# A change to a kernel

A Trainium2 kernel in raw Bass. Each change is traced through the code before it is run; then its result is given, and at the end why.

## The inputs

From the reference program:

~~~python
kernel_name = 'mk_decoder_postln_d1_seqx_r4_7a6ce6'
~~~

The reference program's inputs, by name, type and shape:

~~~text
x: float32 [4, 512, 256]
ctx_1024: float32 [4, 512, 256]
L0_attn_Wq: float32 [256, 256]
L0_attn_bq: float32 [256]
L0_attn_Wk: float32 [256, 256]
L0_attn_bk: float32 [256]
L0_attn_Wv: float32 [256, 256]
L0_attn_bv: float32 [256]
L0_attn_Wo: float32 [256, 256]
L0_attn_bo: float32 [256]
L0_xattn_Wq: float32 [256, 256]
L0_xattn_bq: float32 [256]
L0_xattn_Wk: float32 [256, 256]
L0_xattn_bk: float32 [256]
L0_xattn_Wv: float32 [256, 256]
L0_xattn_bv: float32 [256]
L0_xattn_Wo: float32 [256, 256]
L0_xattn_bo: float32 [256]
L0_ffn_gate_w: float32 [256, 8]
L0_ffn_gate_b: float32 [8]
L0_ffn_w1: float32 [8, 256, 1024]
L0_ffn_b1: float32 [8, 1024]
L0_ffn_w2: float32 [8, 1024, 256]
L0_ffn_b2: float32 [8, 256]
L0_ffn_ws1: float32 [256, 1024]
L0_ffn_bs1: float32 [1024]
L0_ffn_ws2: float32 [1024, 256]
L0_ffn_bs2: float32 [256]
~~~

## The kernel

This version passes the check below. Parts that the changes do not touch are left out, as marked.

~~~python
from contextlib import ExitStack
import concourse.bass as bass
from concourse import mybir
F = mybir.dt.float32
FR = mybir.dt.float32r
I32 = mybir.dt.int32
ACT = mybir.ActivationFunctionType
ALU = mybir.AluOpType
AX = mybir.AxisListType.X
P = 128
B, S, D = 4, 512, 256
T = B * S
NT = S // P
KD = D // P
# ... lines 15 to 28 left out
CT = 2 * P
CHUNKS = T // CT
# ... lines 31 to 36 stand in the diff
PAIRS = HALF // 2
STACK_DMAS = 3 + 2 * 3
def side_blocks(i):
    return [n for n in (i - 1, i + 1) if 0 <= n < NT]
def build(nc, x_d, xT_d, cT_d, w_d, brow_d, bcol_d, gate_w_d, gate_b_d,
          w1_d, b1T_d, w2_d, b2_d, ws1_d, bs1T_d, ws2_d, bs2_d, out_d):
    ctx = ExitStack()
    with ctx:
# ... lines 45 to 52 left out
        X = sb("X", [P, B * NT, D])
# ... lines 54 to 56 left out
        brow = sb("brow", [P, 3, D])
# ... lines 58 to 60 left out
        stats = sb("stats", [P, NT, 6])
        mv = sb("mv", [P, NT, 2])
        rstd = sb("rstd", [P, NT])
# ... lines 64 to 74 left out
        c_s = sb("c_s", [P, 2, KD, S], FR, att)
# ... lines 76 to 83 left out
        c_raw = sb("c_raw", [P, KD, S], F, att)
        v_wait = c_raw[:, :, :].rearrange("p k t -> p (k t)").rearrange("p (n d) -> p n d", n=NT)
        res = sb("res", [P, 2, NT, D], F, att)
# ... lines 87 to 135 left out
        R = {n: sb("r_" + n, [P, B * NT, E], F, mo) for n in
             ("t0", "oh1", "oh2", "lg2", "mask", "c0", "c1", "pos")}
# ... lines 138 to 156 left out
        sb("kept", [P, EW], F, fin)
# ... lines 158 to 161 left out
        fo = sb("fo", [P, B, NT, D], F, fin)
        fin.close()
# ... lines 164 to 170 stand in the diff
          g_ps g_out lg_ps lg_out lgT_ps lgT_out
          ws_in we_in eb_in r_step r_exp r_exp_in r_ps table_ready slots_ready
# ... lines 173 to 175 left out
          """.split()
# ... lines 177 to 182 left out
        def mm3(pe, out, lhs, rhs, first=True, last=True, check=False):
            for n, (a, b) in enumerate(PARTS):
# ... lines 185 to 188 left out
        def _(sp):
# ... lines 190 to 193 left out
            sp.dma_start(brow[:, :, :], brow_d.partition_broadcast(P)).then_inc(s["b_in"], 16)
# ... lines 195 to 198 left out
            for b in range(B):
                sp.dma_start(X[:, NT * b:NT * b + NT, :],
                             x_d[b * S:(b + 1) * S, :].rearrange("(n p) d -> p n d", p=P)).then_inc(s["x_in"], 16)
            sp.dma_start(c_raw[:, :, :], cT_d[:, 0:S].rearrange("(k p) t -> p k t", p=P)).then_inc(s["c_raw_in"], 16)
            sp.wait_ge(s["pad_set"], 4)
            sp.dma_start(slot_rows[:, 0:D].rearrange("(i p) d -> p i d", p=P),
                         attn[:, 0:1, :].broadcast_to([P, TILES, D])).then_inc(s["pad_out"], 16)
            sp.dma_start(slot_rows[:, D:].rearrange("(i p) d -> p i d", p=P), pad_end[:, :, :]).then_inc(s["pad_out"], 16)
            def rows_away(b, h):
                sp.wait_ge(s["qk2_lo"], 4 * b + 2 * h + 1)
                sp.dma_start(k_rows[h].rearrange("l p t -> p l t"), k_s[:, h, :, :].bitcast(F)).then_inc(k_away[h], 16)
                sp.wait_ge(s["qk2_lo"], 4 * b + 2 * h + 2)
# ... lines 211 to 228 left out
            def body(b, first, last):
# ... lines 230 to 247 left out
                if not last:
                    sp.wait_ge(s["v_set"], b + 1)
                    sp.dma_start(c_raw[:, :, :], cT_d[:, bass.ts(nb, S)].rearrange("(k p) t -> p k t", p=P))\
                        .then_inc(s["c_raw_in"], 16)
# ... lines 252 to 255 left out
            sp.wait_ge(s["w1_ps"], 2 * B)
# ... lines 257 to 261 left out
            sp.wait_ge(s["lgT_out"], B)
            sp.wait_ge(s["x_kept"], 2 * B)
# ... lines 264 to 281 left out
            def rows_ahead(i, q):
                t = 2 * i + q
                sp.wait_ge(s["xT_ps"], t + 1)
                sp.dma_start(xs[:, q, :], slot_rows[bass.ts(t + 2, P), 0:D]).then_inc(xs_in[q], 16)
# ... lines 286 to 309 left out
        def _(pool):
            def split(dst, src, free, hi, lo, n):
                for sem_, value in free:
                    pool.wait_ge(s[sem_], value)
                nc.gpsimd.tensor_tensor(dst[:, 0, :, :], src[:, :, :], zero[:, :, :].broadcast_to([P, KD, S]), ALU.add)\
                    .then_inc(s[hi], 1)
                pool.wait_ge(s[hi], n + 1)
                nc.gpsimd.tensor_tensor(dst[:, 1, :, :], src[:, :, :], dst[:, 0, :, :].bitcast(F), ALU.subtract)\
                    .then_inc(s[lo], 1)
            nc.gpsimd.memset(zero[:, :, :], 0.0).then_inc(s["zeroed"], 1)
            pool.wait_ge(s["zeroed"], 1)
# ... lines 321 to 340 left out
            for i in range(4):
                pool.wait_ge(s["wsplit_hi"], i + 1)
                nc.gpsimd.tensor_tensor(W_s[1][:, i, 1, :, :], raw2[:, i, :, :],
                                        W_s[1][:, i, 0, :, :].bitcast(F), ALU.subtract).then_inc(s["wsplit"], 1)
# ... lines 345 to 347 left out
            for b in range(B):
                Xb = X[:, NT * b:NT * b + NT, :]
                nc.gpsimd.tensor_tensor(Xb, Xb, brow[:, 0:1, :].broadcast_to([P, NT, D]), ALU.add)\
# ... lines 351 to 356 left out
            nc.gpsimd.memset(v_aug[:, :, :, DH:DH + 1], 1.0).then_inc(s["masks"], 1)
# ... lines 358 to 371 stand in the diff
                if not first:
                    pool.wait_ge(s["pv_done"], 8 * 2 * b)
                pool.wait_ge(s["v2_out"], 2 * b + 2)
                nc.gpsimd.tensor_tensor(v_aug[:, :, :, 0:DH], v_wait.rearrange("p n (h d) -> p n h d", d=DH),
# ... lines 376 to 398 stand in the diff
            nc.gpsimd.memset(ones[:, :], 1.0).then_inc(s["consts2"], 1)
# ... lines 400 to 418 left out
            nc.gpsimd.tensor_tensor(ws_s[:, 1, KD * HID:], ws[:, KD * HID:], ws_s[:, 0, KD * HID:].bitcast(F),
                                    ALU.subtract).then_inc(s["ws2_lo"], 1)
# ... lines 421 to 423 left out
            def scatter(v, q, first):
# ... lines 425 to 427 left out
                nc.gpsimd.tensor_copy(stage[:, q, :, 0:D], X[:, bass.ds(t, 1), :].broadcast_to([P, 2, D]))
# ... lines 429 to 445 left out
            for b in range(B):
                Xb = X[:, NT * b:NT * b + NT, :]
                nc.gpsimd.tensor_tensor(Xb, Xb, shared_y[:, NT * b:NT * b + NT, :], ALU.add).then_inc(s["x_sum"], 1)
            pool.wait_ge(s["meta_in"], 16)
            def rows_out(t, q):
                pool.wait_ge(s["y_out"], t + 1)
                nc.gpsimd.tensor_copy(yidx[:, q, :], meta[:, bass.ds(t, 1), 0]).then_inc(s["y_idx"], 1)
# ... lines 453 to 462 left out
            for b in range(B):
                if b + 1 < B:
                    y = yl[:, b + 1, :, 0, :]
                    pool.wait_ge(yl_in[b + 1], 16)
                    nc.gpsimd.tensor_tensor(y, y, X[:, NT * (b + 1):NT * (b + 2), :], ALU.add).then_inc(s["f_x"], 1)
# ... lines 468 to 470 left out
        def _(act):
            def copy(out, in_, name):
                nc.scalar.activation(out, in_, ACT.Copy).then_inc(s[name], 1)
            def copy_bias(out, in_, bias, name):
                nc.scalar.activation(out, in_, ACT.Identity, bias=bias).then_inc(s[name], 1)
            def glue_and_attention1(g, n):
                if g is not None:
                    act.wait_ge(s["cb_out"], 2 * g + 1)
                    local_weight(2 * g + 1, 1)
                if n is not None:
                    for j in range(4):
                        act.wait_ge(s["qk1_ps"], 4 * n + j + 1)
                        copy_bias((q1_s, c_s)[j // 2][:, 0, j % 2, :], ps[:, 4 + j, :],
                                  bcol[:, j // 2, j % 2:j % 2 + 1], "qk1_hi")
                    for j in range(2):
                        act.wait_ge(s["v1_ps"], 2 * n + j + 1)
                        copy(v_s[:, 0, 2 * j:2 * j + 2, :], ps[:, j, :].rearrange("p (n d) -> p n d", n=2), "v1_hi")
                if g is not None:
                    act.wait_ge(s["at_ps"], g + 1)
                    copy(a_s[:, 0, :, :], ps[:, 2:4, :], "at_hi")
                def expo(i):
                    act.wait_ge(s["s1_max"], NT * n + i + 1)
                    w = (i + 1) * P
                    nc.scalar.activation(probs[:, i, 0:w], ps[:, 4 + i, 0:w], ACT.Exp, bias=nmax[:, i:i + 1],
                                         accum_out=den[:, 0, i:i + 1]).then_inc(s["s1_exp"], 1)
                def turned(i):
                    act.wait_ge(s["pt_ps"], NT * n + i + 1)
                    at = i * (i + 1) // 2
                    copy(pT_s[:, 0, at:at + i + 1, :],
                         ps[:, PT_BANK[i], 0:(i + 1) * P].rearrange("p (j q) -> p j q", q=P), "pt_hi")
                if n is not None:
                    expo(0)
                    expo(1)
                    turned(0)
                    expo(2)
                    turned(1)
                    expo(3)
                    turned(2)
                    turned(3)
            def gate_rows(g, bank):
                act.wait_ge(s["g_ps"], g + 1)
                copy(x2T, ps[:, bank:bank + 2, :], "g_out")
            def project2(b, first, g):
                act.wait_ge(s["x1_ps"], b + 1)
                copy(a_s[:, 0, :, :], ps[:, 4:6, :], "x1_hi")
                if not first:
                    for h in range(2):
                        act.wait_ge(k_away[h], 16 * b)
                        act.wait_ge(q_away[h], 16 * b)
# ... lines 520 to 531 stand in the diff
                        m, i = u // 2, (u // 2) % NT
                        w = 2 * P * len(side_blocks(i))
                        bank = 2 if a is None and u % 2 else 4
                        at = 2 * UNITS * c + 2 * u
                        act.wait_ge(s["b_ps"], at + 1)
                        if m >= 2:
                            act.wait_ge(s["pv_done"], 8 * c + m - 1)
                        nc.scalar.activation(pT[:, m % 2, u % 2, 0:2 * P], ps[:, bank, 256:512], ACT.Exp, scale=SCALE2)\
                            .then_inc(s["b_exp"], 1)
                        act.wait_ge(s["b_ps"], at + 2)
                        nc.scalar.activation(pT[:, m % 2, u % 2, 2 * P:2 * P + w], ps[:, bank + 1, 0:w], ACT.Exp,
                                             scale=SCALE2).then_inc(s["b_exp"], 1)
                        if u == 9:
                            out_local(c, 0)
                    out_local(c, 1)
                if a is not None:
                    if free:
                        act.wait_ge(s["aug_in"], 64 * a)
                    act.wait_ge(s["augT_ps"], a + 1)
                    copy(augT[:, :], ps[0:4 * HALF, 2, :], "augT_out")
            def out_local(c, g):
                act.wait_ge(s["pv_done"], 8 * c + 4 * g + 4)
                copy(oT[:, g, 0, :], ps[:, 6, :], "oc_out")
            def local_weight(c, h):
                nc.scalar.activation(wloc[:, :, :], dloc[:, h, :, :], ACT.Exp, scale=-SCALE2).then_inc(s["w_exp"], 1)
            def body(b, first, last):
                half(2 * b, None if first else 2 * b - 1, not first)
                glue_and_attention1(None if first else b - 1, None if last else b + 1)
                half(2 * b + 1, 2 * b, True)
                if not first:
                    act.wait_ge(s["cb_out"], 2 * b)
                local_weight(2 * b, 0)
# ... lines 564 to 570 stand in the diff
            project2(0, True, None)
            body(0, True, False)
# ... lines 573 to 575 left out
            half(None, 2 * B - 1, True)
            glue_and_attention1(B - 1, None)
            gate_rows(B - 1, 2)
            def x_rows(c):
                nc.scalar.activation(xs[:, :, :], X[:, bass.ds(2 * c, 2), :], ACT.Copy).then_inc(s["sx_out"], 1)
            def x_turned(c, first=False):
# ... lines 582 to 584 left out
                copy(xT_full[:, :, :], ps[:, 7, :].rearrange("p (k t) -> p k t", k=KD), "sxT_out")
            def shared_gelu(c, first=False):
                for j in range(NH // 2):
# ... lines 588 to 590 left out
                    for i in range(2):
                        last = nc.scalar.activation(h_full[:, 2 * j + i, :], ps[:, j, i * CT:(i + 1) * CT], ACT.Gelu,
                                                    bias=b1T[:, 2 * j + i:2 * j + i + 1])
                    last.then_inc(s["sh_out"], 1)
            act.wait_ge(s["lgT_out"], B)
            act.wait_ge(s["x_kept"], 2 * B)
# ... lines 597 to 653 left out
            for b in range(B):
                act.wait_ge(s["f_bias"], b + 1)
                for n in range(NT):
                    last = nc.scalar.activation(fo[:, b, n, :], fo[:, b, n, :], ACT.Identity,
                                                scale=rstd_f[:, b, n:n + 1], bias=bias_f[:, b, n:n + 1])
                last.then_inc(s["f_out"], 1)
        @block.vector
        def _(dve):
            def lo_of(out, full, hi, name):
                nc.vector.tensor_tensor(out, full, hi.bitcast(F), ALU.subtract).then_inc(s[name], 1)
            def lo_of_bias(out, full, bias, hi, name):
                nc.vector.scalar_tensor_tensor(out=out, in0=full, scalar=bias, in1=hi.bitcast(F),
                                               op0=ALU.add, op1=ALU.subtract).then_inc(s[name], 1)
# ... lines 667 to 669 left out
            for i, scale in enumerate((SCALE1, 1.0)):
                nc.vector.tensor_scalar(qk_hi[:, i, :], qk[:, i, :], scale, None, ALU.mult).then_inc(s["w1_hi"], 1)
            for i, scale in enumerate((SCALE1, 1.0)):
                dve.wait_ge(s["w1_hi"], i + 1)
                nc.vector.scalar_tensor_tensor(out=W_s[0][:, i, 1, :, :].rearrange("p k n -> p (k n)"), in0=qk[:, i, :],
                                               scalar=scale, in1=qk_hi[:, i, :].bitcast(F),
                                               op0=ALU.mult, op1=ALU.subtract).then_inc(s["w1_lo"], 1)
            dve.wait_ge(s["b_in"], 64)
            nc.vector.tensor_scalar(bcol[:, 0, :], bcol[:, 0, :], SCALE1, None, ALU.mult).then_inc(s["bq_set"], 1)
# ... lines 679 to 681 left out
            dve.wait_ge(s["w1_hi"], 3)
            lo_of(W_s[0][:, 2, 1, :, :].rearrange("p k n -> p (k n)"), ps[:, 0, :], vo_hi, "w1_lo")
# ... lines 684 to 695 stand in the diff
                    last = nc.vector.bn_aggr(mv[:, n, :], stats[:, n, :])
# ... lines 697 to 708 stand in the diff
                    last = nc.vector.tensor_tensor(res[:, 1, 2 * j:2 * j + 2, :],
                                                   ps[:, 2 + j, :].rearrange("p (n d) -> p n d", n=2),
                                                   X[:, bass.ds(NT * b + 2 * j, 2), :], ALU.add)
                last.then_inc(s["ln_res"], 1)
            def residual1(b):
                dve.wait_ge(s["p1_den"], b + 1)
                for i in range(NT):
                    if i % 2 == 0:
                        dve.wait_ge(s["w1_ps"], 2 * b + i // 2 + 1)
                    last = nc.vector.scalar_tensor_tensor(
# ... lines 719 to 725 stand in the diff
                if n is not None:
                    for j in range(4):
                        dve.wait_ge(s["qk1_hi"], 4 * n + j + 1)
                        t = (q1_s, c_s)[j // 2]
# ... lines 730 to 742 left out
                def turned(i):
                    dve.wait_ge(s["pt_hi"], NT * n + i + 1)
                    at = i * (i + 1) // 2
                    lo_of(pT_s[:, 1, at:at + i + 1, :],
                          ps[:, PT_BANK[i], 0:(i + 1) * P].rearrange("p (j q) -> p j q", q=P),
                          pT_s[:, 0, at:at + i + 1, :], "pt_lo")
                if n is not None:
                    maximum(0)
                    maximum(1)
                    maximum(2)
                    turned(0)
# ... lines 754 to 760 stand in the diff
                    turned(3)
                    dve.wait_ge(s["s1_exp"], NT * n + NT)
# ... lines 763 to 772 stand in the diff
                nc.vector.tensor_scalar(lgT, ps[:, bank, 0:P], gate_b[:, 0:1], None, ALU.add).then_inc(s["lg_out"], 1)
            def gates(b, bank):
                dve.wait_ge(s["lgT_ps"], b + 1)
                nc.vector.tensor_copy(logits[:, bass.ts(b, NT), :],
                                      ps[:, bank, P:2 * P].rearrange("p (n e) -> p n e", e=32)[:, :, 0:E]).then_inc(s["lgT_out"], 1)
            def project2(b, g, c):
                dve.wait_ge(s["x1_hi"], b + 1)
                lo_of(a_s[:, 1, :, :], ps[:, 4:6, :], a_s[:, 0, :, :], "x1_lo")
# ... lines 781 to 798 stand in the diff
                        k0, nb = max(n - 1, 0), 3 if 0 < n < NT - 1 else 2
                        r0 = k0 - n + 1
                        dve.wait_ge(s["a_ps"], UNITS * a + u + 1)
# ... lines 802 to 812 stand in the diff
                    dve.wait_ge(s["a_red"], UNITS * a + UNITS)
                    nc.vector.tensor_reduce(ncross[:, :, :], mx[:, :, :, :], AX, ALU.min).then_inc(s["aug_step"], 1)
                    dve.wait_ge(s["aug_step"], at + 1)
                    nc.vector.tensor_tensor(dloc[:, h, :, :], mx[:, :, :, 1], ncross[:, :, :], ALU.subtract)
                    nc.vector.tensor_copy(aug[:, :, 0, :], ncross[:, :, :]).then_inc(s["aug_step"], 1)
                    dve.wait_ge(s["aug_step"], at + 2)
                    nc.vector.tensor_tensor(aug[:, :, 1, :], ncross[:, :, :], aug[:, :, 0, :].bitcast(F), ALU.subtract)
                    nc.vector.tensor_copy(aug[:, :, 2, :], dloc[:, h, :, :]).then_inc(s["aug_step"], 1)
                    dve.wait_ge(s["aug_step"], at + 3)
                    nc.vector.tensor_tensor(aug[:, :, 3, :], dloc[:, h, :, :], aug[:, :, 2, :].bitcast(F), ALU.subtract)\
                        .then_inc(s["aug_ready"], 1)
                elif c is not None:
                    out_cross(c, 0)
                if c is not None:
                    out_cross(c, 1)
            def combine(c, h):
# ... lines 829 to 842 left out
                link(nc.vector.tensor_tensor(cw[:, 0, :, :], wloc[:, :, :], l_loc, ALU.mult))
                link(nc.vector.tensor_tensor(cw[:, 1, :, :], cw[:, 0, :, :], l_side, ALU.add))
                link(nc.vector.reciprocal(cw[:, 2, :, :], cw[:, 1, :, :]))
                link(nc.vector.tensor_tensor(cw[:, 0, :, :], wloc[:, :, :], cw[:, 2, :, :], ALU.mult))
                nc.vector.tensor_tensor(cmb[:, :, :, :], part(1, 0, DH),
                                        cw[:, 2, :, :].unsqueeze(3).broadcast_to([P, NT, HALF, DH]), ALU.mult)
                link(nc.vector.tensor_tensor(cw[:, 1, :, :], cw[:, 0, :, :], cw[:, 3, :, :], ALU.add))
                av = attn[:, :, h * P:(h + 1) * P].rearrange("p n (j d) -> p n j d", d=DH)
                link(nc.vector.tensor_tensor(av, part(0, 0, DH),
                                             cw[:, 1, :, :].unsqueeze(3).broadcast_to([P, NT, HALF, DH]), ALU.mult))
# ... lines 853 to 869 stand in the diff
            with dve.Fori(1, B - 1) as b:
# ... lines 871 to 879 stand in the diff
            def link(ins):
# ... lines 881 to 883 left out
            def bc(x):
                return x[:, :].unsqueeze(2).broadcast_to([P, B * NT, E])
# ... lines 886 to 903 left out
            def y_out(c):
                dve.wait_ge(s["sy_ps"], c + 1)
                nc.vector.tensor_tensor(shared_y[:, bass.ds(2 * c, 2), :], ps[:, 4:6, 0:D],
                                        b2b[:, 0:1, :].broadcast_to([P, 2, D]), ALU.add).then_inc(s["sy_out"], 1)
            dve.wait_ge(s["lgT_out"], B)
# ... lines 909 to 913 left out
            dve.wait_ge(s["lgT_out"], B)
# ... lines 915 to 923 left out
            tt(r1["e2"][:, :], r1["m2"][:, :], r1["m1"][:, :], ALU.subtract).then_inc(s["r_exp_in"], 1)
            tt(R["mask"][:, :, :], R["oh1"][:, :, :], R["oh2"][:, :, :], ALU.add).then_inc(s["r_exp_in"], 1)
# ... lines 926 to 1000 left out
            def sums(b):
# ... lines 1002 to 1009 left out
                nc.vector.tensor_tensor(fo[:, b, :, :], yl[:, b, :, 0, :], yl[:, b, :, 1, :], ALU.add).then_inc(s["f_step"], 1)
# ... lines 1011 to 1019 left out
                nc.vector.tensor_scalar(var_f[:, b, :], mean_f[:, b, :, 1], EPS, None, ALU.add).then_inc(s["f_var"], 1)
            def bias(b):
                dve.wait_ge(s["f_pow"], b + 1)
                nc.vector.scalar_tensor_tensor(out=bias_f[:, b, :], in0=mean_f[:, b, :, 0], scalar=-1.0,
                                               in1=rstd_f[:, b, :], op0=ALU.mult, op1=ALU.mult).then_inc(s["f_bias"], 1)
            sums(0)
            for b in range(1, B):
                sums(b)
                bias(b - 1)
            bias(B - 1)
        @block.tensor
        def _(pe):
            def keep_clock(n, w=None, bank=5):
                w = W_s[1][:, 0, 0, :, :].rearrange("p k n -> p (k n)") if w is None else w
                for _ in range(n):
                    nc.tensor.matmul(ps[:, bank, :], w[:, 0:P], w, start=True, stop=True)
            def turn(bank, src, name):
                for n in range(NT):
                    for k in range(KD):
                        m = nc.tensor.transpose(ps[:, bank + k, n * P:(n + 1) * P], src(n)[:, k * P:(k + 1) * P], ident[:, :])
                m.then_inc(s[name], 1)
            def rows_of_res(slot):
                return lambda n: res[:, slot, n, :]
            def rows_of(bank, src, w, i, name):
                for n in range(NT):
                    for k in range(KD):
                        m = mm3(pe, ps[:, bank + n // 2, (n % 2) * D:(n % 2 + 1) * D],
                                lambda l: src[:, l, k, n * P:(n + 1) * P], lambda l: w[:, i, l, k, :],
# ... lines 1048 to 1054 stand in the diff
                    if n is None:
                        keep_clock(WARM)
                if n is not None:
                    if isinstance(n, int) and n == 0:
# ... lines 1059 to 1065 left out
                        for k in range(KD):
                            m = nc.tensor.matmul(ps[:, 1, 0:D], bcol[:, 2, k:k + 1].broadcast_to([P, P]),
# ... lines 1068 to 1078 left out
                if n is not None:
# ... lines 1080 to 1082 left out
                    rows_of(0, a_s, w, 2, "v1_ps")
# ... lines 1084 to 1087 left out
                if n is not None:
# ... lines 1089 to 1091 left out
                    for i in range(NT):
                        wd = max(i + 1, 2) * P
                        for k in range(KD):
                            m = mm3(pe, ps[:, 4 + i, 0:wd], lambda l: q1_s[:, l, k, i * P:(i + 1) * P],
                                    lambda l: c_s[:, l, k, 0:wd], k == 0, k == KD - 1)
                        nc.tensor.matmul(ps[:, 4 + i, i * P:(i + 1) * P], mask_s[:, 0, :], mask_s[:, 1, :],
                                         start=False, stop=True, skip_group_check=True).then_inc(s["s1_ps"], 1)
                if g is not None:
                    pe.wait_ge(s["at_lo"], g + 1)
                    rows_of(2, a_s, W_s[1], 3, "w2_ps")
                    if n is None:
                        keep_clock(WARM)
                if n is not None:
                    pe.wait_ge(s["v1_lo"], 2 * n + 2)
                    for i in range(NT):
# ... lines 1107 to 1110 left out
                        m.then_inc(s["pt_ps"], 1)
                    for i in range(NT):
                        pe.wait_ge(s["pt_lo"], NT * n + i + 1)
                        for j in range(i + 1):
                            m = mm3(pe, ps[:, i // 2, (i % 2) * D:(i % 2 + 1) * D],
                                    lambda l: pT_s[:, l, i * (i + 1) // 2 + j, :], lambda l: v_s[:, l, j, :], j == 0, j == i)
                        if i % 2:
# ... lines 1118 to 1127 stand in the diff
                    for n in range(NT):
                        m = nc.tensor.matmul(ps[32 * n:32 * n + E, bank, 0:P], gate_w[:, k, :], x2T[:, k, n * P:(n + 1) * P],
                                             start=k == 0, stop=k == KD - 1, skip_group_check=True)
                m.then_inc(s["lg_ps"], 1)
# ... lines 1132 to 1148 stand in the diff
                    if j == 1:
                        pe.wait_ge(s["x1_lo"], b + 1)
                    if j >= 2:
                        pe.wait_ge(s["qk2_lo"], 4 * b + j - 1)
                    src = (c_s, a_s)[j % 2]
                    for k in range(KD):
# ... lines 1155 to 1172 stand in the diff
                    if i == 0 and (full or g):
                        pe.wait_ge(s["oc_out"], 2 * c + g)
                    for j in range(4):
                        nc.tensor.matmul(ps[32 * j:32 * j + 32, 6, i * P:(i + 1) * P],
                                         v_aug[:, i, hc * HALF + 4 * g + j, :],
                                         pT[:, m % 2, j // 2, (j % 2) * P:(j % 2 + 1) * P],
                                         start=True, stop=True, skip_group_check=True)
                def pv_sides(m):
# ... lines 1181 to 1183 left out
                    if i == 0 and (full or g):
                        pe.wait_ge(s["os_out"], 2 * c + g)
                    w = len(sides) * P
                    for j in range(4):
                        out = ps[32 * j:32 * j + 32, 7, :].rearrange("p (n q) -> p n q", q=P)[:, sides[0]:sides[-1] + 1:2, :]
                        last = nc.tensor.matmul(
                            out, v_aug[:, i, hc * HALF + 4 * g + j, :],
# ... lines 1191 to 1193 left out
                if c is not None:
                    pe.wait_ge(s["k_ones"], 1)
                    pe.wait_ge(s["aug_in"], 64 * (c + 1))
                for u in range(UNITS):
                    if a is not None:
                        p, n = u // NT, u % NT
                        k0, nb = max(n - 1, 0), 3 if 0 < n < NT - 1 else 2
                        if u == 0:
                            pe.wait_ge(stacked[ha], 16 * STACK_DMAS * (b + 1))
                        if u >= 2:
                            pe.wait_ge(s["a_red"], UNITS * a + u - 1)
                        for j in range(2):
                            m = nc.tensor.matmul(ps[:, 2 * (u % 2) + j, 0:nb * P],
                                                 q_stack[0:96, ha * HALF + 2 * p + j, n * P:(n + 1) * P],
                                                 k_stack[0:96, ha * (HALF // 2) + p, k0 * P:(k0 + nb) * P],
                                                 start=True, stop=True)
                        m.then_inc(s["a_ps"], 1)
                    if c is not None:
                        g, i, p = u // 8, (u // 2) % NT, hc * (HALF // 2) + 2 * (u // 8) + u % 2
# ... lines 1213 to 1220 stand in the diff
                        qv = q_stack[:, 2 * p:2 * p + 2, :]
                        nc.tensor.matmul(ps[:, bank, 256:512].rearrange("p (h q) -> p h q", h=2),
# ... lines 1223 to 1227 left out
                        nc.tensor.matmul(ps[:, bank + 1, 0:w].rearrange("p (h n q) -> p h n q", h=2, q=P),
# ... lines 1229 to 1242 left out
            def turn_out(c):
                pe.wait_ge(s["oc_out"], 2 * c + 2)
                pe.wait_ge(s["os_out"], 2 * c + 2)
                for n in range(NT):
                    for k in range(2):
                        for g in range(2):
                            m = nc.tensor.transpose(ps[:, n, (2 * k + g) * P:(2 * k + g + 1) * P],
# ... lines 1250 to 1284 stand in the diff
            def turn_chunk(c, first=False):
# ... lines 1286 to 1450 left out
~~~

## The check

Each version is built for the chip and then run in the instruction-level simulator with its race detector on. The run must end, and the outputs must be finite and agree with the reference within bounds. A version can fail by a data race, a semaphore race, a deadlock, NaN or inf, wrong values, a read of memory that it has not written, or a refusal by the build. The simulator fills memory that was never written with NaN and refuses most reads of bytes that still belong to an earlier tile. The race detector takes semaphore waits and drains, with what follows from them, as order. Queue order serves between TensorE's matmuls and transposes, except in the row-tile case below; on another engine it does not order a compute instruction's write after an earlier compute instruction's read, whatever the distance. It also counts as data races, when nothing orders them, two engines on one PSUM bank and 32-partition quadrant, reads included; two matmuls from different row tiles of one tiling mode into one bank and quadrant; and two Pool instructions in which different Q7 cores both read or both write the same 16 partitions, the cores being counted from each operand's start partition. A wait on an engine's compute instruction covers its earlier compute instructions. Most reads of SBUF or PSUM bytes last written under another tensor's name are refused, padding included.

## Change 1, to the kernel above

~~~diff
--- before.py
+++ after.py
@@ -31,6 +31,8 @@
 EARLY = 4
 WARM = 24
 WARM_B = 16
+WARM_Q = 10
+WARM_G = 5
 WARM_E = 20
 ROW = D + 2
 PARTS = ((0, 0), (0, 1), (1, 0))
@@ -164,7 +166,7 @@
         ps = ctx.enter_context(nc.psum_tensor("ps", [P, 8, 512], F))
         names = """x_in w1_in w2_in w1_hi w1_lo wvo_ps bvo_ps bvo bq_set b_in x_raw_in c_raw_in wsplit wsplit_hi consts consts2 masks xbo pad_set pad_out
           xa_hi xa_lo qk1_ps qk1_hi qk1_lo v1_ps v1_hi v1_lo s1_ps s1_max s1_exp p1_den
-          pt_ps pt_hi pt_lo w1_ps ln_res ln_step ln_pow ln_out x_kept zeroed k_ones
+          pt_ps pt_hi pt_lo w1_ps ln_res ln_step ln_pow x1_out x2_sub x2_out x_kept zeroed k_ones
           x1_ps x1_hi x1_lo ctx_hi ctx_lo qk2_ps qk2_hi qk2_lo aug_in v_set
           a_ps a_red aug_step aug_ready augT_ps augT_out b_ps b_exp pv_done oc_out os_out
           cb_ps w_exp cb_step cb_out v2_ps v2_out at_ps at_hi at_lo w2_ps
@@ -358,14 +360,20 @@
             def norm_pow(c):
                 pool.wait_ge(s["ln_step"], 3 * c + 3)
                 nc.gpsimd.tensor_tensor(rstd[:, :], var_eps[:, :], half_pow[:, :], ALU.pow).then_inc(s["ln_pow"], 1)
-            def keep(b, c, bias):
-                pool.wait_ge(s["ln_out"], c + 1)
-                Xb = X[:, bass.ts(b, NT), :]
-                if bias:
-                    nc.gpsimd.tensor_tensor(Xb, res[:, 0, :, :], brow[:, 2:3, :].broadcast_to([P, NT, D]), ALU.add)\
-                        .then_inc(s["x_kept"], 1)
-                else:
-                    nc.gpsimd.tensor_copy(Xb, res[:, 1, :, :]).then_inc(s["x_kept"], 1)
+            def keep_x1(b):
+                pool.wait_ge(s["x1_out"], b + 1)
+                nc.gpsimd.tensor_tensor(X[:, bass.ts(b, NT), :], res[:, 0, :, :],
+                                        brow[:, 2:3, :].broadcast_to([P, NT, D]), ALU.add).then_inc(s["x_kept"], 1)
+            def norm_x2(g, c):
+                pool.wait_ge(s["ln_pow"], c + 1)
+                rows = res[:, 1, :, :]
+                nc.gpsimd.tensor_tensor(rows, rows, mv[:, :, 0:1].broadcast_to([P, NT, D]), ALU.subtract)\
+                    .then_inc(s["x2_sub"], 1)
+                pool.wait_ge(s["x2_sub"], g + 1)
+                nc.gpsimd.tensor_tensor(rows, rows, rstd[:, :].unsqueeze(2).broadcast_to([P, NT, D]), ALU.mult)\
+                    .then_inc(s["x2_out"], 1)
+                pool.wait_ge(s["x2_out"], g + 1)
+                nc.gpsimd.tensor_copy(X[:, bass.ts(g, NT), :], res[:, 1, :, :]).then_inc(s["x_kept"], 1)
             def body(b, first, last):
                 if not last:
                     split(a_s, x_raw, (("x_raw_in", 16 * b + 32), ("qk2_ps", 4 * b + 4)), "xa_hi", "xa_lo", b + 1)
@@ -376,23 +384,24 @@
                                         brow[:, 1:2, :].rearrange("p o (h d) -> p o h d", d=DH)
                                         .broadcast_to([P, NT, HEADS, DH]), ALU.add)\
                     .then_inc(s["v_set"], 1)
+                if not last:
+                    norm_pow(1 if first else 2 * b)
+                    keep_x1(b + 1)
+                    split(c_s, c_raw, (("w1_ps", 2 * b + 4), ("c_raw_in", 16 * b + 32)), "ctx_hi", "ctx_lo", b + 1)
                 if not first:
-                    norm_pow(2 * b)
-                    keep(b - 1, 2 * b, False)
-                if not last:
-                    norm_pow(2 * b + 1)
-                    keep(b + 1, 2 * b + 1, True)
-                    split(c_s, c_raw, (("w1_ps", 2 * b + 4), ("c_raw_in", 16 * b + 32)), "ctx_hi", "ctx_lo", b + 1)
+                    c = 2 * b if last else 2 * b + 1
+                    norm_pow(c)
+                    norm_x2(b - 1, c)
             norm_pow(0)
             split(c_s, c_raw, (("w1_ps", 2), ("c_raw_in", 16)), "ctx_hi", "ctx_lo", 0)
-            keep(0, 0, True)
+            keep_x1(0)
             pool.wait_ge(s["masks"], 4)
             body(0, True, False)
             with pool.Fori(1, B - 1) as b:
                 body(b, False, False)
             body(B - 1, False, True)
             norm_pow(2 * B - 1)
-            keep(B - 1, 2 * B - 1, False)
+            norm_x2(B - 1, 2 * B - 1)
             pool.wait_ge(s["lgT_out"], B)
             pool.wait_ge(s["x_kept"], 2 * B)
             nc.gpsimd.memset(upper[:, :], 1.0).then_inc(s["consts2"], 1)
@@ -520,12 +529,13 @@
                 for j, (dst, blk) in enumerate(((k_s, 0), (q_s, 0), (k_s, 1), (q_s, 1))):
                     act.wait_ge(s["qk2_ps"], 4 * b + j + 1)
                     copy_bias(dst[:, blk, 0, :], ps[:, 7 - j % 2, :], bcol[:, 4 - j % 2, blk:blk + 1], "qk2_hi")
-                    if j == 0 and g is not None:
-                        gate_rows(g, 0)
-                act.wait_ge(s["ctx_lo"], b + 1)
-                for i in range(2):
-                    act.wait_ge(s["v2_ps"], 2 * b + i + 1)
-                    copy(v_wait[:, 2 * i:2 * i + 2, :], ps[:, 4 + i, :].rearrange("p (n d) -> p n d", n=2), "v2_out")
+                    if j == 1:
+                        act.wait_ge(s["ctx_lo"], b + 1)
+                        for i in range(2):
+                            act.wait_ge(s["v2_ps"], 2 * b + i + 1)
+                            copy(v_wait[:, 2 * i:2 * i + 2, :], ps[:, 4 + i, :].rearrange("p (n d) -> p n d", n=2), "v2_out")
+                    if j == 2 and g is not None:
+                        gate_rows(g, 4)
             def half(a, c, free):
                 if c is not None:
                     for u in range(UNITS):
@@ -564,7 +574,7 @@
                 if not last:
                     project2(b + 1, False, None if first else b - 1)
                 else:
-                    gate_rows(b - 1, 0)
+                    gate_rows(b - 1, 4)
             act.wait_ge(s["b_in"], 64)
             act.wait_ge(s["bq_set"], 1)
             glue_and_attention1(None, 0)
@@ -684,12 +694,12 @@
             dve.wait_ge(s["bvo_ps"], 1)
             nc.vector.tensor_tensor(brow[:, 0, :], ps[:, 1, 0:D], brow[:, 0, :], ALU.add).then_inc(s["bvo"], 1)
             nc.vector.memset(k_stack[96:P, :, :].bitcast(F), 1.0).then_inc(s["k_ones"], 1)
-            def norm_stats(c, slot):
+            def norm_stat(n, slot, c=None):
+                last = nc.vector.bn_stats(stats[:, n, :], res[:, slot, n, :])
+                if c is not None:
+                    last.then_inc(s["ln_step"], 1)
+            def norm_var(c):
                 at = 3 * c
-                dve.wait_ge(s["ln_res"], c + 1)
-                for n in range(NT):
-                    last = nc.vector.bn_stats(stats[:, n, :], res[:, slot, n, :])
-                last.then_inc(s["ln_step"], 1)
                 dve.wait_ge(s["ln_step"], at + 1)
                 nc.vector.memset(var_eps[:, :], 0.0)
                 for n in range(NT):
@@ -697,12 +707,28 @@
                 last.then_inc(s["ln_step"], 1)
                 dve.wait_ge(s["ln_step"], at + 2)
                 nc.vector.tensor_scalar(var_eps[:, :], mv[:, :, 1], EPS, None, ALU.add).then_inc(s["ln_step"], 1)
-            def norm_apply(c, slot):
-                dve.wait_ge(s["ln_pow"], c + 1)
-                for n in range(NT):
-                    last = nc.vector.tensor_scalar(res[:, slot, n, :], res[:, slot, n, :], mv[:, n, 0:1], rstd[:, n:n + 1],
-                                                   ALU.subtract, ALU.mult)
-                last.then_inc(s["ln_out"], 1)
+            def norm_x1(n, c):
+                if n == 0:
+                    dve.wait_ge(s["ln_pow"], c + 1)
+                last = nc.vector.tensor_scalar(res[:, 0, n, :], res[:, 0, n, :], mv[:, n, 0:1], rstd[:, n:n + 1],
+                                               ALU.subtract, ALU.mult)
+                if n == NT - 1:
+                    last.then_inc(s["x1_out"], 1)
+            def norms(u, c1, c2, done):
+                if u == 0:
+                    dve.wait_ge(s["ln_res"], done)
+                stats1, var1, rows1 = ((0, 1, 2, 3), 4, (6, 7, 8, 10)) if c1 is not None else ((), None, ())
+                stats2, var2 = (((5, 11, 12, 13), 14) if c1 is not None else ((0, 1, 2, 3), 4)) if c2 is not None else ((), None)
+                if u in stats1:
+                    norm_stat(stats1.index(u), 0, c1 if u == stats1[-1] else None)
+                if u in stats2:
+                    norm_stat(stats2.index(u), 1, c2 if u == stats2[-1] else None)
+                if u == var1:
+                    norm_var(c1)
+                if u == var2:
+                    norm_var(c2)
+                if u in rows1:
+                    norm_x1(rows1.index(u), c1)
             def residual2(b):
                 for j in range(2):
                     dve.wait_ge(s["w2_ps"], 2 * b + j + 1)
@@ -719,7 +745,7 @@
                         out=res[:, 0, i, :], in0=ps[:, i // 2, (i % 2) * D:(i % 2 + 1) * D], scalar=den[:, 1, i:i + 1],
                         in1=X[:, bass.ds(NT * b + i, 1), :].rearrange("p o d -> p (o d)"), op0=ALU.mult, op1=ALU.add)
                 last.then_inc(s["ln_res"], 1)
-            def glue_and_attention1(g, n, cg, cn):
+            def glue_and_attention1(g, n, kept):
                 first = isinstance(n, int) and n == 0
                 if g is not None:
                     combine(2 * g + 1, 1)
@@ -754,7 +780,7 @@
                     maximum(3)
                     turned(1)
                 if g is not None:
-                    dve.wait_ge(s["x_kept"], cg if cn is None else cg - 1)
+                    dve.wait_ge(s["x_kept"], kept)
                     residual2(g)
                 if n is not None:
                     turned(2)
@@ -763,10 +789,8 @@
                     nc.vector.reciprocal(den[:, 1, :], den[:, 0, :]).then_inc(s["p1_den"], 1)
                     if first:
                         dve.wait_ge(s["xbo"], B)
-                    elif g is None:
-                        dve.wait_ge(s["x_kept"], cn)
                     else:
-                        dve.wait_ge(s["x_kept"], cn - 1)
+                        dve.wait_ge(s["x_kept"], kept)
                     residual1(n)
             def gate_logits(g, bank):
                 dve.wait_ge(s["lg_ps"], g + 1)
@@ -781,18 +805,17 @@
                 for j, (t, blk) in enumerate(((k_s, 0), (q_s, 0), (k_s, 1), (q_s, 1))):
                     dve.wait_ge(s["qk2_hi"], 4 * b + j + 1)
                     lo_of_bias(t[:, blk, 1, :], ps[:, 7 - j % 2, :], bcol[:, 4 - j % 2, blk:blk + 1], t[:, blk, 0, :], "qk2_lo")
-                    if j == 0 and g is not None:
-                        gate_logits(g, 3)
                     if j == 1 and c is not None:
                         if g is None:
                             dve.wait_ge(s["pad_out"], 32)
-                        else:
-                            gates(g, 3)
                         combine(c, 0)
+                if g is not None:
+                    gate_logits(g, 7)
+                    gates(g, 7)
             def out_cross(c, g):
                 dve.wait_ge(s["pv_done"], 8 * c + 4 * g + 4)
                 nc.vector.tensor_copy(oT[:, g, 1, :], ps[:, 7, :]).then_inc(s["os_out"], 1)
-            def half(a, c, h, norms=()):
+            def half(a, c, h, ln=None):
                 if a is not None:
                     for u in range(UNITS):
                         p, n = u // NT, u % NT
@@ -802,11 +825,8 @@
                         nc.vector.tensor_reduce(mx[:, n, 2 * p:2 * p + 2, r0:r0 + nb],
                                                 ps[:, 2 * (u % 2):2 * (u % 2) + 2, 0:nb * P].rearrange("p h (b k) -> p h b k", k=P),
                                                 AX, ALU.max, negate=True).then_inc(s["a_red"], 1)
-                        for k, (ln, slot) in enumerate(norms):
-                            if u == 1 + 3 * k:
-                                norm_stats(ln, slot)
-                            if u == 3 + 3 * k:
-                                norm_apply(ln, slot)
+                        if ln is not None:
+                            norms(u, *ln)
                         if u == 9 and c is not None:
                             out_cross(c, 0)
                     at = 3 * a
@@ -853,17 +873,22 @@
                 nc.vector.tensor_tensor(av, av, cmb[:, :, :, :], ALU.add).then_inc(s["cb_out"], 1)
             def body(b, first, last):
                 half(2 * b, None if first else 2 * b - 1, 0)
-                glue_and_attention1(None if first else b - 1, None if last else b + 1, 2 * b, 2 * b + 1)
-                half(2 * b + 1, 2 * b, 1, (() if first else ((2 * b, 1),)) + (() if last else ((2 * b + 1, 0),)))
+                glue_and_attention1(None if first else b - 1, None if last else b + 1, 1 if first else 2 * b)
+                half(2 * b + 1, 2 * b, 1, (1, None, 2) if first else (None, 2 * b, 2 * b + 1) if last
+                     else (2 * b, 2 * b + 1, 2 * b + 2))
                 if not last:
                     project2(b + 1, None if first else b - 1, 2 * b)
                 else:
-                    gate_logits(b - 1, 3)
-                    gates(b - 1, 3)
                     combine(2 * b, 0)
-            glue_and_attention1(None, 0, None, 0)
-            norm_stats(0, 0)
-            norm_apply(0, 0)
+                    gate_logits(b - 1, 7)
+                    gates(b - 1, 7)
+            glue_and_attention1(None, 0, None)
+            dve.wait_ge(s["ln_res"], 1)
+            for n in range(NT):
+                norm_stat(n, 0, 0 if n == NT - 1 else None)
+            norm_var(0)
+            for n in range(NT):
+                norm_x1(n, 0)
             project2(0, None, None)
             dve.wait_ge(s["masks"], 2)
             body(0, True, False)
@@ -871,9 +896,11 @@
                 body(b, False, False)
             body(B - 1, False, True)
             half(None, 2 * B - 1, 1)
-            glue_and_attention1(B - 1, None, 2 * B - 1, None)
-            norm_stats(2 * B - 1, 1)
-            norm_apply(2 * B - 1, 1)
+            glue_and_attention1(B - 1, None, 2 * B - 1)
+            dve.wait_ge(s["ln_res"], 2 * B)
+            for n in range(NT):
+                norm_stat(n, 1, 2 * B - 1 if n == NT - 1 else None)
+            norm_var(2 * B - 1)
             gate_logits(B - 1, 4)
             gates(B - 1, 4)
             k = [0]
@@ -1048,7 +1075,7 @@
                                 k == 0, k == KD - 1)
                     if n % 2:
                         m.then_inc(s[name], 1)
-            def glue_and_attention1(g, n, cg, cn):
+            def glue_and_attention1(g, n, done):
                 w = W_s[0]
                 if g is not None:
                     turn_out(2 * g + 1)
@@ -1118,10 +1145,9 @@
                             m.then_inc(s["w1_ps"], 1)
                     if g is None:
                         keep_clock(WARM, w[:, 0, 0, :, :].rearrange("p k n -> p (k n)"))
-                if n is not None:
-                    pe.wait_ge(s["ln_res"], cn + 1)
-                elif cg is not None:
-                    pe.wait_ge(s["ln_res"], cg + 1)
+                if g is not None and n is not None:
+                    keep_clock(WARM_G)
+                pe.wait_ge(s["ln_res"], done)
             def gate_logits(g, bank):
                 pe.wait_ge(s["g_out"], g + 1)
                 for k in range(KD):
@@ -1132,17 +1158,15 @@
             def gates(g, bank):
                 pe.wait_ge(s["lg_out"], g + 1)
                 nc.tensor.transpose(ps[:, bank, P:2 * P], lgT, ident[:, :]).then_inc(s["lgT_ps"], 1)
-            def project2(b, cn, c, g):
+            def project2(b, c, g):
                 w = W_s[1]
                 if c is None:
                     pe.wait_ge(s["wsplit"], 4)
                 else:
                     pe.wait_ge(s["oc_out"], 2 * c + 2)
                     pe.wait_ge(s["os_out"], 2 * c + 2)
-                pe.wait_ge(s["ln_out"], cn + 1)
+                pe.wait_ge(s["x1_out"], b + 1)
                 turn(4, rows_of_res(0), "x1_ps")
-                if g is not None:
-                    turn(0, rows_of_res(1), "g_ps")
                 for j, blk in enumerate((0, 0, 1, 1)):
                     if j == 0:
                         pe.wait_ge(s["ctx_lo"], b + 1)
@@ -1155,18 +1179,24 @@
                         m = mm3(pe, ps[:, 7 - j % 2, :], lambda l: w[:, 1 - j % 2, l, k, blk * P:(blk + 1) * P],
                                 lambda l: src[:, l, k, :], k == 0, k == KD - 1)
                     m.then_inc(s["qk2_ps"], 1)
-                    if j == 0 and g is not None:
-                        gate_logits(g, 3)
                     if j == 1:
-                        if g is not None:
-                            gates(g, 3)
-                            pe.wait_ge(s["lgT_out"], g + 1)
                         if c is not None:
                             pe.wait_ge(s["augT_out"], c + 2)
                             turn_out(c)
-                rows_of(4, c_s, w, 2, "v2_ps")
+                        rows_of(4, c_s, w, 2, "v2_ps")
+                    if j == 2:
+                        pe.wait_ge(s["v2_out"], 2 * b + 2)
+                        if g is not None:
+                            pe.wait_ge(s["x2_out"], g + 1)
+                            turn(4, rows_of_res(1), "g_ps")
+                if g is not None:
+                    pe.wait_ge(s["qk2_lo"], 4 * b + 3)
+                    gate_logits(g, 7)
+                keep_clock(WARM if c is None else WARM_Q)
+                if g is not None:
+                    gates(g, 7)
                 pe.wait_ge(s["qk2_lo"], 4 * b + 4)
-            def half(b, a, c, ha, hc, full, v2=None):
+            def half(b, a, c, ha, hc, full):
                 def pv_local(m):
                     g, i = m // NT, m % NT
                     pe.wait_ge(s["b_exp"], 2 * (UNITS * c + 2 * m + 2) - 1)
@@ -1213,8 +1243,6 @@
                         bank = 2 if a is None and u % 2 else 4
                         old = u - 1 if a is not None else u - 2
                         waits = old >= 0 or (a is not None and full)
-                        if u == 0 and v2 is not None:
-                            pe.wait_ge(s["v2_out"], v2)
                         if waits:
                             pe.wait_ge(s["b_exp"], 2 * (UNITS * c + old) + 1)
                         sides = side_blocks(i)
@@ -1250,35 +1278,36 @@
                                                     oT[:, g, k, n * P:(n + 1) * P], ident[:, :])
                 m.then_inc(s["cb_ps"], 1)
             def body(b, first, last):
-                half(b, 2 * b, None if first else 2 * b - 1, 0, 1, not first, 2 * b + 2)
-                if first:
-                    pe.wait_ge(s["v2_out"], 2 * b + 2)
+                half(b, 2 * b, None if first else 2 * b - 1, 0, 1, not first)
                 pe.wait_ge(s["augT_out"], 2 * b + 1)
-                glue_and_attention1(None if first else b - 1, None if last else b + 1, 2 * b, 2 * b + 1)
+                glue_and_attention1(None if first else b - 1, None if last else b + 1,
+                                    2 if first else 2 * b + 1 if last else 2 * b + 2)
                 pe.wait_ge(s["v_set"], b + 1)
                 half(b, 2 * b + 1, 2 * b, 1, 0, not first)
                 if not last:
-                    project2(b + 1, 2 * b + 1, 2 * b, None if first else b - 1)
+                    project2(b + 1, 2 * b, None if first else b - 1)
                 else:
                     pe.wait_ge(s["oc_out"], 4 * b + 2)
-                    pe.wait_ge(s["ln_out"], 2 * b + 1)
-                    turn(0, rows_of_res(1), "g_ps")
-                    gate_logits(b - 1, 3)
-                    gates(b - 1, 3)
-                    pe.wait_ge(s["lgT_out"], b)
+                    pe.wait_ge(s["os_out"], 4 * b + 2)
                     pe.wait_ge(s["augT_out"], 2 * b + 2)
                     turn_out(2 * b)
-                    keep_clock(WARM_B)
+                    pe.wait_ge(s["x2_out"], b)
+                    turn(4, rows_of_res(1), "g_ps")
+                    keep_clock(WARM_B, bank=6)
+                    gate_logits(b - 1, 7)
+                    keep_clock(WARM_G, bank=6)
+                    gates(b - 1, 7)
+                    pe.wait_ge(s["lgT_out"], b)
                 pe.wait_ge(s["cb_out"], 2 * b + 1)
-            glue_and_attention1(None, 0, None, 0)
-            project2(0, 0, None, None)
+            glue_and_attention1(None, 0, 1)
+            project2(0, None, None)
             body(0, True, False)
             with pe.Fori(1, B - 1) as b:
                 body(b, False, False)
             body(B - 1, False, True)
             half(None, None, 2 * B - 1, 0, 1, True)
-            glue_and_attention1(B - 1, None, 2 * B - 1, None)
-            pe.wait_ge(s["ln_out"], 2 * B)
+            glue_and_attention1(B - 1, None, 2 * B)
+            pe.wait_ge(s["x2_out"], B)
             turn(2, rows_of_res(1), "g_ps")
             gate_logits(B - 1, 4)
             gates(B - 1, 4)
~~~

### Trace

1. The diff, hunk by hunk.
 - Constants WARM_Q and WARM_G are added. Semaphore `ln_out` goes; `x1_out`, `x2_sub`, `x2_out` come.
 - Pool: `keep` becomes `keep_x1` and `norm_x2`. The latter normalises `res[:,1]` in place and copies it to X. Body order becomes pow, keep_x1, split c_s, then pow and norm_x2.
 - Act: `project2` moves the v2 copies (banks 4, 5) to j==1 and gate_rows to j==2, bank 4.
 - Vector: `norm_stat`, `norm_var`, `norm_x1` are spread by `norms(u, c1, c2, done)`; gate_logits and gates use bank 7; `kept` thresholds change.
 - PE: `done` thresholds; rows_of(4) at j==1, turn(4) at j==2, gate logits on bank 7, keep_clock fillers; the `v2` waits in half go.

2. Norm indices. First body: `(1, None, 2)`, so c1=1. A middle body b=1 gives `(2b, 2b+1, 2b+2)` = (2, 3, 4): the x1 norm is c=2, the x2 norm c=3. The last body, b=3, gives `(None, 6, 7)`; the tail uses c=7 = 2B-1. Total 0..7. Pool: first `norm_pow(1)`, middle `norm_pow(2b)` then `norm_pow(2b+1)`, last `norm_pow(2b)`=6, tail 7. These agree. ln_step is three per c: the stat increments once, norm_var twice; Pool waits 3c+3.

3. ln_res order in a body's glue: residual2(g) then residual1(n). Count before body 0: 1. Body 0: residual1(1), 2. Body 1: 3 and 4. Body 2: 5 and 6. Body 3: 7. Tail: 8. `done` for first is 2, middle 2b+2 = 4, 6, last 2b+1 = 7, tail 2B = 8. The PE values match the same numbers.

4. x_kept order on Pool: keep_x1(0)=1, body 0 keep_x1(1)=2, body 1 keep_x1(2)=3, norm_x2(0)=4, body 2: 5, 6, body 3: norm_x2(2)=7, tail norm_x2(3)=8. Vector waits in body b=1: `kept`=2b=2, before residual2(0), which reads X of block 0 and writes res[:,1]. X block 0 was kept at 1, satisfied. Body 2: kept 4 covers norm_x2(0), whose copy read res[:,1]. Body 3: 6. Tail: 2B-1=7. Body 0: kept=1, residual1(1) writes res[:,0] after keep_x1(0) read it. Does anything increment out of order? All are Pool, in program order with waits. Closed.

5. Does residual2 overwrite res[:,1] while PE still transposes it? g_ps for g completes; act copies; gates end with Vector waiting lgT_ps in project2, earlier on Vector's stream than the next glue. lgT_ps follows g_ps on PE. Closed. Likewise residual1 writes res[:,0], read by turn x1_ps; Vector waited x1_hi. Closed.

6. stats and mv shared across c. In a middle half, norm 2b: stats at u=0..3, var at u=4 writes mv and var_eps. Rows1 at u=6,7,8,10 read mv, rstd. Norm 2b+1 stats n=0 at u=5: writes stats[0] after bn_aggr read them. bn_aggr precedes ln_step at+2, which norm_var waits before the tensor_scalar. Ordered. Others at 11, 12, 13, var at 14. The var2 memset of var_eps: previously Pool norm_pow(2b) read it; norm_x1 waited ln_pow ≥ 2b+1, closing it. bn_aggr writes mv at u=14: norm_x1 at u=10 read mv on the same engine; a Vector write after an earlier read needs order. Before mv is written, norm_var waits `ln_step ≥ 3c2+1`, incremented by the stat at u=13, which is a Vector instruction after u=10. A wait on an engine's compute instruction covers its earlier compute instructions, so that closes. In the tail, c=7's mv write follows Pool norm_x2(2) for c=6 reading mv: kept 7 was waited in the tail glue. Middle body c1=2b, mv writes: Pool's norm_x2(b-2) read mv; x_kept ≥ 2b covers it for b=2 (4). Good.
 rstd: Pool norm_pow(2b+1) writes rstd while norm_x1(2b) reads it on Vector: Pool waits ln_step 3c+3, which follows. norm_pow(2b) writes rstd after Pool norm_x2 read it: same Pool, and Pool waits x2_out g+1 and then ln_step; closed.

7. Is the stats[0] write by the stat at u=5 ordered after the previous write? Same engine write order with waits ln_step at+1 in between. Final var2 waits only 3c2+1, incremented at u=13, covering u=5. Good. norm_var(c1) waits 3c1+1, incremented at u=3.

8. `norm_x1` waits ln_pow at u=6 while PE needs a_red to proceed. Pool before norm_pow(2b) in body b: split a_s waits `x_raw_in`, `qk2_ps` 4b+4; v_set waits v2_out 2b+2 and pv_done 16b; v_set add. pv_done 8*2b: completes with half(2b-1), i.e. in half one of body b. Those are before. No cycle. After: keep_x1 waits x1_out, given at u=10. split c_s waits w1_ps 2b+4 done in glue, and c_raw_in 16b+32, from SP after v_set. Then norm_pow(2b+1) needs var2 at u=14, no dependence on Pool. Project2(b+1) needs x1_out b+2 and ctx_lo b+2; it gets v2_out from Act after ctx_lo. `x2_out` g+1 is waited at j==2; norm_x2 follows without further PE need. No cycle there.

9. PSUM in project2. PE j=0 writes bank 7, j=1 bank 6, j=2 bank 7, j=3 bank 6. x1 turn in banks 4, 5; j==1 waits x1_lo for a_s. turn_out(c) writes banks 0..3 at j==1. rows_of(4) writes banks 4, 5 after x1_lo: read done. src at rows_of is c_s, ctx_lo waited. Vector `lo_of_bias` j=0 reads bank 7 while PE j=2 waits `qk2_lo` 4b+1: closed. After j=2, PE waits v2_out then turns into banks 4, 5: Act's copies done. v2 copies at Act j==1 sit after j=1's copy_bias and before j=2. Act writes v_wait aliased on c_raw: ctx_lo wait before. Closed. v_wait earlier contents are read by Pool v_set before the c_raw DMA. Fine.
 gate_logits(g, 7): bank 7 read by Act/Vector for j=2; PE waits qk2_lo 4b+3. gate_logits waits g_out. Act gate_rows after j==2's copy, before j=3. j=3 in PE writes bank 6 at wait qk2_lo 4b+2. Good.
 keep_clock default bank 5: PE writes bank 5 after gate_logits waited g_out (Act copy of banks 4:6 done). With g None in project2(0) or project2(1): bank 5 last read by Act's v2 copy, v2_out waited. Good.
 Does Vector read bank 7 logits while PE writes it? gate_logits on Vector waits lg_ps and writes lgT; PE gates waits lg_out. PE next writes bank 7 in half, pv_sides: the Vector `gates` read of bank 7 must finish. In the old code PE waited `lgT_out` in project2; here that wait is removed. Project2 ends with only `qk2_lo 4b+4`. In Vector, qk2_lo j=3 is before gate_logits/gates. So is the next bank 7 write ordered otherwise? In body b following, half(2b, 2b-1) full: pv_sides waits `os_out` only for `i == 0 and (full or g)`: os_out ≥ 2c+g with c=2b-1, for g=0 already reached earlier (project2 waited os_out 2c+2 of c-1). But half waits before it: `stacked`, and `aug_in 64(c+1)`; here body(b) half: c=2b-1, aug_in 64*2b, for which Act's/PE's augT_ps(2b-1) was earlier. a_red: from u>=2, PE waits `a_red ≥ UNITS*a + u - 1`; at u=2, UNITS*a+1. Vector's half for a comes after project2's gates, so a_red beyond UNITS*a proves gates done. The pv for m starts where? pv_sides waits b_exp, which needs b_ps of unit pairs 2m+1, so m=0 needs units 0 and 1 and cannot precede unit 1's scores. The left-out lines 1229-1242 decide whether pv_sides(0) issues at u=1, before the wait at u=2.

10. Which order? Act's b_exp of u=1 needs b_ps for u=1; PE's scores for c at u: with a not None, bank 4, `old = u-1` waits b_exp. pv placed directly at u=1 would stall PE; the `m>=2: pv_done 8c+m-1` and out_local at u==9 (pv_done 8c+4) imply m=3 done around u≥8 or 9, so a lagged pv is indicated. At u==9 Act waits pv_done 8c+4 after exp 9, and Act's m=4 (u=8) waits pv_done 8c+3: these allow a lag of one or two units. PE's wait on a_red at u=2 precedes any pv issued at u≥2. Also, in the last body gates are followed by an explicit `lgT_out` b. For the ordinary body, pv_local writes bank 6 only, also not at issue.

11. The bank 7 j=3 interplay: Vector combine(c,0) now precedes gate_logits in project2, waits cb_ps from turn_out at j==1 on PE. PE's j=2 waits qk2_lo 4b+1; v2_out. Then qk2_lo 4b+3 needs Vector past combine; combine needs local weights from Act: `local_weight(2b,0)` runs in Act body before project2. Fine. Last body: Vector combine then gates; Act `gate_rows(b-1, 4)` after cb_out/local_weight; Act body waits `cb_out 2b` then local_weight, project2. PE turn(4) after oc_out, os_out; bank 4, 5 last read by Act exps at u=15: pv_done/oc_out follows them. keep_clock bank 6: oc_out waited. gate logits bank 7: os_out waited. Closed.

12. The glue's keep_clock(WARM_G) writes bank 5 after residual matmuls; bank 5 earlier held scores `ps[:,4+i]` for i=1, read by Vector maximum, Act expo. PT_BANK is unseen; pt turns in PT_BANK may include bank 5, but pt_lo for every i is awaited by PE before pv matmuls. Exps: pt transposes need probs. Closed. Later Act exps read bank 4 onward only after new scores. turn at a_ps banks 0..3: PE waits ln_res done, both residuals read. Good.

13. Pool legality: `norm_x2` uses broadcast SBUF operands, fp32 tensor_tensor, each core in its own partitions, with waits between. `res` subtract waits ln_pow, which implies stats read complete. mv slice [P,NT,1] broadcast is legal. In the tail, Pool's x_kept reaches 8 = 2B. Removed v2_out waits in half: project2 itself waits v2_out 2b+2. half's bank 4 in body: gate_rows read banks 4, 5 by g_out, waited in gate_logits.

14. Weighing: norm counters, ln_res, x_kept and the PSUM moves close. The riskiest access is PE's next use of bank 7 after the removed `lgT_out` wait; `pe.wait_ge(s["a_red"], UNITS * a + u - 1)` at u=2 orders it, given the lag of pv. The forecast is a pass, with residual risk in the unprinted pv placement.

Verdict before the run: it passes the check (chance of passing: 71 in 100).

### Result

The version passed the check. It also gave the right result on a Trainium2 chip.

## Why change 1 passed

A near version failed with a data race:

~~~text
PsumBankConflict: PSUM bank conflict (core 0): PE WRITE(ps) and the earlier DVE READ(ps) both use PSUM bank 7, partitions 0-31, and nothing orders them: the earlier instruction is DVE instruction #459 and engine PE is only synchronized with DVE instructions through #458.
Prior Instruction I-3117 : DVE TensorCopy wait:S[s_lgT_ps]>=3 out=[dt.float32@logits_set+64:[[128, 128], [1, 32]]] in=[dt.float32@ps_set+3712:[[4096, 128], [32, 4], [1, 8]]]  update:S[s_lgT_out]++1
[cut]
~~~

From that version to this one:

~~~diff
--- before.py
+++ after.py
@@ -1298,4 +1298,5 @@
                     keep_clock(WARM_G, bank=6)
                     gates(b - 1, 7)
+                    pe.wait_ge(s["lgT_out"], b)
                 pe.wait_ge(s["cb_out"], 2 * b + 1)
             glue_and_attention1(None, 0, 1)
~~~

The place where the change could most easily have broken is PSUM bank 7 at the end of the last body. There Vector now runs `combine(2 * b, 0)` first and `gate_logits(b - 1, 7)`, `gates(b - 1, 7)` after it. PE's closing `pe.wait_ge(s["cb_out"], 2 * b + 1)` therefore no longer covers the copy in `gates`. PE's tail `half(None, None, 2 * B - 1, 0, 1, True)` has `a` None, so no `a_red` wait stands in it, and `pv_sides` writes bank 7. The line that orders the pair is `pe.wait_ge(s["lgT_out"], b)`, with b = 3.

The near version lacks just that line. Its message names the DVE TensorCopy waiting on `s_lgT_ps` >= 3 and updating `s_lgT_out`, the `gates` copy for block 2, against a PE write of bank 7, partitions 0-31. PE was synchronized only through #458, likely the `lgT` tensor_scalar that raises `lg_out`. The PE instruction is cut from the print; likely it is the first `pv_sides` matmul of the tail.

The rule comes from the message and the Trainium skill's PSUM page: two engines on one bank and 32-partition quadrant need an ordering, reads included.

In the middle bodies, `project2` drops its `lgT_out` wait; there the `a_red` wait at u = 2 orders PE behind `gates`, provided no bank 7 matmul is issued earlier.

The trace in hindsight. The forecast was right. Steps 9 and 10 decided it, following bank 7 after the removed wait to `a_red` at u = 2 in the middle bodies. Step 10 also cites the explicit `lgT_out` in the last body, but never says why it is needed: the tail half has no `a_red`, and `cb_out` now precedes the copy. Step 11 closes the last body on `oc_out` and `os_out` alone and does not reach the later bank 7 write. Steps 9 and 10 rest on left-out lines for the placement of `pv_sides` and its waits, step 11 for `combine`, step 12 for `PT_BANK`. The pass shows that in the simulator bank 7 is ordered in the middle bodies too; the pv placement itself stays unprinted.

To carry over. When a change reorders two Vector blocks ahead of a PE wait on the first, check that PE's next write to the PSUM bank the second block reads is still behind a wait on that read, in the tail as well as in the loop.
